# A change to a kernel

A Trainium2 kernel in Tile for eight cores. Each change is traced through the code before it is run; then its result is given, and at the end why.

## The kernel

This version passes the check below. Lines that stand in the diff are not repeated here, as marked.

~~~python
from contextlib import ExitStack
import numpy as np
from concourse import bass, mybir
from concourse.libnrt import PhysicalAddress, get_dma_mask_from_physical
from concourse.kernels.custom_comms.operand import DstId, remote_transfer
BF = mybir.dt.bfloat16
F32 = mybir.dt.float32
I32 = mybir.dt.int32
AF = mybir.ActivationFunctionType
ALU = mybir.AluOpType
AX = mybir.AxisListType
PE, ACT, DVE, POOL = (
    mybir.EngineType.PE,
    mybir.EngineType.Activation,
    mybir.EngineType.DVE,
    mybir.EngineType.Pool,
)
GROUPS = [list(range(8))]
E20 = float(np.exp(20.0))
EM20 = float(np.exp(-20.0))
SAFE = 64.0
def input_shard_spec():
    return {"L0_attn_a_x": ("core_a", ("core_b", "hbm"), None)}
class K:
    def __init__(self, tc, ins, outs):
        self.tc, self.nc, self.ins, self.out = tc, tc.nc, ins, outs[0]
    def t(self, shape, dt, name, tag=None, pool=None):
        return (pool or self.cur).tile(shape, dt, name=name, tag=tag or name)
    def ps(self, shape, dt=F32, which="mm"):
        return self.pools[which].tile(shape, dt, name=which, tag=which)
    def rsqrt(self, src, shape, name):
        nc = self.nc
        ti = self.t(shape, I32, name + "_i")
        y = self.t(shape, F32, name + "_y")
        a = self.t(shape, F32, name + "_a")
        nc.vector.tensor_scalar(ti[:], src.bitcast(I32), 1, None, ALU.logical_shift_right)
        nc.vector.tensor_scalar(y[:].bitcast(I32), ti[:], -1.0, 1597463007.0, ALU.mult, ALU.add)
        for _ in range(2):
            nc.vector.tensor_tensor(a[:], y[:], y[:], ALU.mult)
# ... lines 40 to 56 stand in the diff
        p = self.ps([128, n, 128], BF, "tr")
        for i, s in enumerate(srcs):
            nc.tensor.transpose(p[:, i], s, self.ident)
        copy(dst, p[:])
    def vcopy(self, dst, src):
# ... lines 62 to 70 stand in the diff
        tc, cc = self.tc, self.cc
        for arm in tc.SwitchCoreId([POOL], n=128):
            p = arm.pa.phys
            tr = []
            for j in (1, 2, 3):
                d = PhysicalAddress.from_phys(p ^ j)
                mask = (0x1F << (5 * (j - 1))) & get_dma_mask_from_physical(p, p ^ j)
                assert mask.bit_count() == 5
                tr.append(
                    remote_transfer(
                        dst_ids=[DstId(rid=d.rid, pnc=d.pnc)],
                        dma_engine_mask=mask,
                        remote_sem=sem.sem,
                        src=own,
                        dst=recv[j - 1],
                    )
                )
            cc.remote_dma_fused(tr)
        cc.wait_inc(sem, 15, acquire=[r for r in recv])
    def setup(self):
        nc, ins = self.nc, self.ins
        t = self.t
        x = ins["L0_attn_a_x"]
        self.xb = t([128, 4, 256], BF, "xb")
# ... lines 95 to 103 stand in the diff
        c[:, :128] = np.eye(128)
        c[:, 128:256] = np.triu(np.ones((128, 128)))
        c[0, 256:384] = 1.0
        for q in range(128):
            if q % 32 < 16:
                c[q % 16, 384 + q] = 1.0
        cst = t([128, 512], BF, "cst")
        nc.gpsimd.dma_start(cst[:], nc.inline_tensor(c, name="cst_bf")[:])
        self.ident, self.tri, self.row0 = cst[:, :128], cst[:, 128:256], cst[:, 256:384]
        self.sel16 = cst[0:16, 384:512]
        p = np.arange(128)
        f = np.zeros((128, 4), np.float32)
        f[:, 0] = (p // 16) % 2 == 0
        f[:, 1] = (p // 16) % 2 == 1
        f[:, 2] = (p // 32) % 2 == 0
        f[:, 3] = (p // 32) % 2 == 1
        cf = t([128, 4], F32, "cf")
        rm = np.zeros((8, 128, 3), np.float32)
        for r in range(8):
            for j in (1, 2, 3):
                rm[r, :, j - 1] = ((r % 4) ^ j) < (r % 4)
        self.rmask = t([128, 3], F32, "rmask")
        tab = nc.inline_tensor(rm.reshape(8 * 128, 3), name="rank_tab")
        def wload(name, key, eng, o):
            w = ins[key]
            tl = t([128, 2, w.shape[1]], BF, name)
            eng.dma_start(tl[:], w[:].rearrange("(c p) o -> p c o", p=128))
            return tl
        off = 0
        self.roff = {}
        for key in ("L0_attn_a_bqkv", "L0_attn_a_bout", "L0_ffn_b0", "L0_ffn_b1", "L0_attn_b_bqkv", "L0_attn_b_bo"):
# ... lines 135 to 141 stand in the diff
        wt = t([128, 2], BF, "wt")
        nc.scalar.dma_start(nd[:], ins["L0_attn_a_quad_nodes"][:].partition_broadcast(128))
        nc.scalar.dma_start(wt[:], ins["L0_attn_a_quad_weights"][:].partition_broadcast(128))
        nc.sync.dma_start(cf[:], nc.inline_tensor(f, name="cst_f")[:])
        om = t([128, 2, 2, 32], BF, "om")
        for r in range(2):
            nc.scalar.dma_start(
                om[:, :, r], ins["L0_attn_a_omega"][:][r].rearrange("h d m -> (h d) m").rearrange("(c p) m -> p c m", p=128)
            )
        self.Wout = wload("Wout", "L0_attn_a_Wout", nc.sync, 256)
        self.gw = wload("gw", "L0_ffn_gate_w", nc.sync, 8)
        w0 = wload("w0", "L0_ffn_w0", nc.sync, 256)
        w1 = wload("w1", "L0_ffn_w1", nc.sync, 256)
        wb = t([128, 6, 256], BF, "wb")
        nc.sync.dma_start(wb[:], ins["L0_attn_b_Wqkv"][:].rearrange("(c p) i -> p c i", p=128))
        wo = wload("wo", "L0_attn_b_Wo", nc.sync, 256)
# ... lines 158 to 180 stand in the diff
        nc.gpsimd.tensor_tensor(sqh[:], sq[:], self.expo[:, 0:2], ALU.pow)
        self.OM = t([128, 2, 2, 2, 32], BF, "OM")
        for par in range(2):
            for r in range(2):
                nc.gpsimd.tensor_scalar(
                    self.OM[:, :, par, r], om[:, :, r], sqh[:, r : r + 1], cf[:, par : par + 1], ALU.mult, ALU.mult
                )
        fs = t([128, 4], F32, "fs")
        tmp = t([128, 2], F32, "fs_t")
        for i, src in enumerate((nd, wt)):
            nc.gpsimd.tensor_tensor(tmp[:], src[:], cf[:, 2:4], ALU.mult)
            nc.gpsimd.tensor_tensor(fs[:, i : i + 1], tmp[:, 0:1], tmp[:, 1:2], ALU.add)
# ... lines 193 to 199 stand in the diff
        self.W01T = t([128, 2, 512], BF, "W01T")
        self.WbT = t([128, 2, 768], BF, "WbT")
        self.WoT = t([128, 2, 256], BF, "WoT")
        for k in range(2):
            ks = slice(128 * k, 128 * k + 128)
# ... lines 205 to 211 stand in the diff
            )
# ... lines 213 to 218 stand in the diff
        nc.vector.tensor_copy(wqs[:], wq[:])
        self.wqk = t([128, 1], F32, "wqk")
        nc.gpsimd.tensor_tensor(self.wqk[:], wqs[:, 0:1], wqs[:, 1:2], ALU.mult)
        pr = t([1, 16], F32, "wpr")
        nc.vector.tensor_tensor(pr[:], wqr[:, 0], wqr[:, 1], ALU.mult)
        mxw = t([1, 1], F32, "wmx")
        nc.vector.reduce_max(mxw[:], pr[:], axis=AX.X, apply_absolute_value=True)
        self.flag = t([1, 1], I32, "wflag")
        nc.vector.tensor_scalar(self.flag[:], mxw[:], SAFE / 16.0, None, ALU.is_gt)
    def bias(self, key, n=None, o=0):
        off = self.roff[key] + o
        return self.rows[:, off : off + n]
    def sum_squares(self, ss, qk, n, pool):
        nc = self.nc
        sqr = self.t([128, 512], F32, "sqr%d" % n)
        nc.scalar.activation(sqr[:], qk, AF.Square)
        nc.vector.reduce_sum(ss, sqr[:].rearrange("p (h d) -> p h d", d=16), axis=AX.X)
# ... lines 236 to 248 stand in the diff
                i = 2 * pair + n
                qk = self.ps([128, 512])
                self.linear(qk[:], hTs[i], self.Wqkv, "L0_attn_a_bqkv")
# ... lines 252 to 275 stand in the diff
        def feature(which, p):
            c, j = p // 4, p % 4
            rows = slice(32 * j, 32 * j + 32)
            pr = self.ps([128, 512])
            nc.tensor.matmul(
                pr[:],
                self.OM[rows, c].rearrange("p a r m -> p (a r m)"),
                qkT[rows, 2 * which + c],
                start=True,
                stop=True,
                tile_position=(32 * j, 0),
            )
            e = t([128, 512], BF, "a_e%d" % (p % 4))
# ... lines 289 to 295 stand in the diff
                    phiKt[:, p],
                    [self.phiK[p][:, 128 * i : 128 * i + 128] for i in range(4)],
                    self.vcopy if p % 2 else self.acopy,
                )
        for p in range(8):
            feature(1, p)
# ... lines 302 to 343 stand in the diff
                self.phiQ[p][:, tok],
                self.St[:, i, p],
                start=False,
                stop=True,
                skip_group_check=True,
            )
        dn = t([128, 16], F32, "a_dn%d" % i)
        nc.vector.tensor_scalar(dn[:], cx[:, :, 16], 1e-6, None, ALU.max)
        nc.vector.reciprocal(dn[:], dn[:])
        z = t([128, 256], BF, "a_z%d" % i)
        nc.vector.tensor_tensor(
            z[:].rearrange("p (h d) -> p h d", d=16),
            cx[:, :, 0:16],
            dn[:].unsqueeze(2).to_broadcast([128, 16, 16]),
            ALU.mult,
        )
# ... lines 360 to 367 stand in the diff
        for i in range(4):
            sp = self.ps([128, 8, 34], F32, "ev")
            for p in range(8):
                nc.tensor.matmul(
                    sp[:, p],
                    phiKt[:, p, i],
                    self.Va[:, i, 2 * p : 2 * p + 2].rearrange("p a d -> p (a d)"),
                    start=p == 0,
                    stop=True,
                    skip_group_check=True,
                )
            for par in range(2):
                rows = slice(64 * par, 64 * par + 64)
                dst, src = Sc[rows, i], sp[rows, :, 17 * par : 17 * par + 17]
                if i == 0:
                    nc.vector.tensor_copy(dst, src)
                else:
                    nc.vector.tensor_tensor(dst, src, Sc[rows, i - 1], ALU.add)
        rec = self.rec
        self.exchange3([rec[:, j] for j in range(3)], Sc[:, 3].rearrange("p a d -> p (a d)"), self.cc.sems[0])
        base = t([128, 136], F32, "st_base")
        nc.vector.tensor_scalar(base[:], rec[:, 0], self.rmask[:, 0:1], None, ALU.mult)
        for j in (1, 2):
            nc.vector.scalar_tensor_tensor(base[:], rec[:, j], self.rmask[:, j : j + 1], base[:], ALU.mult, ALU.add)
        b3 = base[:].rearrange("p (a d) -> p a d", d=17)
        for i in range(4):
            for par in range(2):
                rows = slice(64 * par, 64 * par + 64)
                dst = self.St[rows, i, :, 17 * par : 17 * par + 17]
                if i == 0:
# ... lines 398 to 495 stand in the diff
        rv = nc.values_load(self.flag[0:1, 0:1], min_val=0, max_val=1)
        with tc.If(rv > 0):
            for i in range(4):
                tok = slice(128 * i, 128 * i + 128)
                mxs = t([128, 16, 32], BF, "m_pad")
                nc.vector.memset(mxs[:], 0.0)
                mf = t([128, 16, 4], F32, "m_f")
                for h in range(16):
                    g, j = h // 4, h % 4
                    rows = slice(32 * j, 32 * j + 32)
                    for s in range(4):
                        sp = self.ps([128, 512])
                        nc.tensor.matmul(
                            sp[:].rearrange("p (a n) -> p a n", a=2),
                            self.QT[rows, g, tok],
                            self.KT[rows, s, :, g],
                            start=True,
                            stop=True,
                            tile_position=(32 * j, 0),
                        )
                        nc.vector.reduce_max(mf[:, h, s : s + 1], sp[:], axis=AX.X, negate=True)
                nc.vector.tensor_reduce(mxs[:, :, 16], mf[:], axis=AX.X, op=ALU.min)
                mT = self.ps([128, 4, 128], BF, "tr")
                flat = mxs[:].rearrange("p h d -> p (h d)")
                for g in range(4):
                    nc.tensor.transpose(mT[:, g], flat[:, 128 * g : 128 * g + 128], self.ident)
                nc.vector.tensor_tensor(self.QT[:, :, tok], self.QT[:, :, tok], mT[:], ALU.add)
    def attention(self):
        nc, tc, t = self.nc, self.tc, self.t
        own, theirs = (0, 1), (2, 4, 6, 3, 5, 7)
        flat = []
        self.last = {}
        for phase, kbs in enumerate((own, theirs)):
            for half in range(2):
                for gp in range(2):
                    items = [(phase, half, gp, kbp, 2 * gp + gg, j) for kbp in kbs for gg in range(2) for j in range(4)]
                    flat += items
                    self.last[items[-1]] = kbs[0]
        first = {0: own[0], 1: theirs[0]}
# ... lines 535 to 543 stand in the diff
            sp = self.sp.tile([128, 3, 2, 256], F32, name="sc", tag="sc")
            S[u] = sp
            for kk in range(2):
                for b, (phase, half, gp, kbp, g, j) in enumerate(chunks[u]):
                    rows = slice(32 * j, 32 * j + 32)
                    nc.tensor.matmul(
                        sp[:, b, kk],
                        self.KT[rows, kbp // 2, kbp % 2, g, 128 * kk : 128 * kk + 128],
                        self.QT[rows, g, 256 * half : 256 * half + 256],
                        start=True,
                        stop=True,
                        tile_position=(32 * j, 0),
                        skip_group_check=True,
                    )
        def expo(u):
            n = len(chunks[u])
            p = self.pbuf.tile([128, 3, 2, 256], BF, name="pe", tag="pe")
            P[u] = p
            nc.scalar.activation(p[:, 0:n], S[u][:, 0:n], AF.Exp)
        def pv(u):
            p = P[u]
            for kk in range(2):
                for b, it in enumerate(chunks[u]):
                    phase, half, gp, kbp, g, j = it
                    key = (phase, half, gp)
                    if key not in zb:
                        zb[key] = self.zp.tile([128, 2, 256], F32, name="zacc", tag="zacc")
                    gg = g % 2
                    nc.tensor.matmul(
                        zb[key][32 * j : 32 * j + 32, gg],
                        self.Vp[:, kbp // 2, 2 * (kbp % 2) + kk, 4 * g + j],
                        p[:, b, kk],
                        start=kbp == first[phase] and kk == 0 and gg == 0,
                        stop=kk == 1,
                        tile_position=(0, 32 * j),
                        skip_group_check=True,
                    )
            for it in chunks[u]:
                if it in self.last:
                    phase, half, gp = it[:3]
                    if phase == 0:
                        nc.vector.tensor_copy(zo[:, half, gp], zb[it[:3]][:])
                    else:
                        nc.vector.tensor_tensor(
                            self.zs[half][:, 2 * gp : 2 * gp + 2], zb[it[:3]][:], zo[:, half, gp], ALU.add
                        )
                        if (half, gp) == (0, 1):
                            self.epilogue(0)
        N = len(chunks)
        scores(0)
        scores(1)
        for u in range(N):
            expo(u)
            if u + 2 < N:
                scores(u + 2)
            pv(u)
    def epilogue(self, half):
        nc, t = self.nc, self.t
        tiles = [2 * half, 2 * half + 1]
        x3 = t([128, 2, 256], F32, "x3")
        zs = self.zs[half]
        for n, i in enumerate(tiles):
            zt = self.ps([128, 16, 32], BF, "tr")
            for g in range(4):
                nc.tensor.transpose(
                    zt[:, 4 * g : 4 * g + 4].rearrange("p h d -> p (h d)"), zs[:, g, 128 * n : 128 * n + 128], self.ident
                )
            rc = t([128, 16], F32, "e_rc%d" % n)
            nc.vector.reciprocal(rc[:], zt[:, :, 16])
            zn = t([128, 256], BF, "e_zn%d" % n)
            nc.vector.tensor_tensor(
                zn[:].rearrange("p (h d) -> p h d", d=16),
                zt[:, :, 0:16],
                rc[:].unsqueeze(2).to_broadcast([128, 16, 16]),
                ALU.mult,
            )
            zT = t([128, 2, 128], BF, "e_zT%d" % n)
            self.transpose_to(zT[:], [zn[:, 0:128], zn[:, 128:256]], self.vcopy)
            o = self.ps([128, 256], F32, "ev")
# ... lines 623 to 629 stand in the diff
        ev, cc, recv = self.ev[half], self.cc, self.cc.sems[3 + half]
        inc = cc.remote_dma_broadcast_einops(
            ev[:].rearrange("p r t d -> p r (t d)"),
            xo[:].rearrange("p t d -> p (t d)"),
            remote_sem=recv,
            repeat="R p f -> S p R f",
        )
        cc.wait_inc(recv, inc, acquire=[ev[:]])
        dst = self.out[:].flatten_outer_dims().rearrange("(r h t p) d -> h p r t d", r=8, h=2, t=2)
        for r in range(8):
            nc.sync.dma_start(dst[half][:, r], ev[:, r])
def kernel(tc, ins, outs):
    k = K(tc, ins, outs)
    with tc.sbuf_pool(name="sb", bufs=1) as sb:
        k.sb = k.cur = sb
        k.KV = k.t([128, 4, 2, 1536], BF, "KV")
        k.KT = k.KV[:, :, :, 0:1024].rearrange("p s a (g n) -> p s a g n", g=4)
        k.Vc = k.KV[:, :, :, 1024:1536].rearrange("p s a (t d) -> p s a t d", t=2)
        k.rec = k.t([128, 3, 136], F32, "st_rec")
        k.ev = [k.t([128, 8, 2, 256], BF, "ev%d" % h) for h in range(2)]
        shared = [k.KV[:, 1:4], k.rec[:], k.ev[0][:], k.ev[1][:]]
        with tc.collective(replica_groups=GROUPS, shared_outs=shared, sems=5) as cc:
            k.cc = cc
            with ExitStack() as stack:
                run(k, tc, sb, stack)
def three_pools(k, tc, st):
    k.pools = {
        n: st.enter_context(tc.psum_pool(name=n, bufs=b, reuse_waits="tile")) for n, b in (("mm", 4), ("tr", 2), ("ev", 2))
    }
def run(k, tc, sb, stack):
    with ExitStack() as st:
        three_pools(k, tc, st)
        k.setup()
# ... lines 663 to 690 stand in the diff
    k.cur = at
    with tc.psum_pool(name="sc", bufs=2, reuse_waits="tile") as sp, tc.psum_pool(
        name="z", bufs=1, reuse_waits="tile"
    ) as zp, tc.psum_pool(name="mi", bufs=1, reuse_waits="tile") as mi, tc.sbuf_pool(name="pb", bufs=4) as pbuf:
        k.sp, k.zp, k.pbuf = sp, zp, pbuf
        k.pools = dict.fromkeys(("mm", "tr", "ev"), OneTag(mi))
        k.attention()
    with ExitStack() as st:
        three_pools(k, tc, st)
        k.epilogue(1)
class OneTag:
    def __init__(self, pool):
        self.pool = pool
    def tile(self, shape, dt, name, tag):
        return self.pool.tile(shape, dt, name=name, tag="mi")
~~~

## The check

Each version is built for the chip and then run in the instruction-level simulator with its race detector on. The run must end, and the outputs must be finite and agree with the reference within bounds. A version can fail by a data race, a semaphore race, a deadlock, NaN or inf, wrong values, a read of memory that it has not written, or a refusal by the build. The simulator fills memory that was never written with NaN and refuses most reads of bytes that still belong to an earlier tile. Tile gives a tile its slot at its first write; tiles of one tag take their slots in the order in which the code first writes them, while other ready work may be reordered; a deadlock over slots is found when the kernel is built.

## Change 1, to the kernel above

~~~diff
--- before.py
+++ after.py
@@ -40,17 +40,21 @@
             nc.vector.scalar_tensor_tensor(a[:], src, -0.5, a[:], ALU.mult, ALU.mult)
             nc.vector.scalar_tensor_tensor(y[:], a[:], 1.5, y[:], ALU.add, ALU.mult)
         return y
-    def layernorm(self, x, name, eng=None):
-        nc = self.nc
-        st = self.t([128, 6], F32, name + "_st")
-        mv = self.t([128, 2], F32, name + "_mv")
-        rs = self.t([128, 1], F32, name + "_rs")
-        nc.vector.bn_stats(st[:], x)
-        nc.vector.bn_aggr(mv[:], st[:])
-        nc.gpsimd.tensor_scalar(rs[:], mv[:, 1:2], 1e-5, None, ALU.add)
-        nc.gpsimd.tensor_tensor(rs[:], rs[:], self.expo[:, 2:3], ALU.pow)
+    def stats(self, xs, name):
+        nc, n = self.nc, len(xs)
+        st = self.t([128, n, 6], F32, name + "_st")
+        mv = self.t([128, n, 2], F32, name + "_mv")
+        rs = self.t([128, n], F32, name + "_rs")
+        for i, x in enumerate(xs):
+            nc.vector.bn_stats(st[:, i], x)
+            nc.vector.bn_aggr(mv[:, i], st[:, i])
+        nc.gpsimd.tensor_scalar(rs[:], mv[:, :, 1], 1e-5, 1.0, ALU.add, ALU.mult)
+        nc.gpsimd.tensor_tensor(rs[:], rs[:], self.expo[:, 2 : 2 + n], ALU.pow)
+        return mv, rs
+    def layernorm(self, x, name, stat_of=None):
+        mv, rs = self.stats([x if stat_of is None else stat_of], name)
         h = self.t([128, 256], BF, name + "_h")
-        (eng or nc.vector).tensor_scalar(h[:], x, mv[:, 0:1], rs[:], ALU.subtract, ALU.mult)
+        self.nc.vector.tensor_scalar(h[:], x, mv[:, 0, 0:1], rs[:, 0:1], ALU.subtract, ALU.mult)
         return h
     def transpose_to(self, dst, srcs, copy):
         nc, n = self.nc, len(srcs)
@@ -62,9 +66,11 @@
         self.nc.vector.tensor_copy(dst, src)
     def acopy(self, dst, src):
         self.nc.scalar.copy(dst, src)
-    def linear(self, dst, hT, w, key, o=0):
+    def linear(self, dst, hT, w, key, o=0, res=None):
         nc, n = self.nc, dst.shape[-1]
         nc.tensor.matmul(dst, self.row0, self.bias(key, n, o), start=True, stop=False)
+        if res is not None:
+            nc.tensor.matmul(dst, self.ident, res, start=False, stop=False)
         for k in range(2):
             nc.tensor.matmul(dst, hT[:, k], w[:, k, o : o + n], start=False, stop=k == 1)
     def exchange3(self, recv, own, sem):
@@ -95,9 +101,9 @@
         xr = x[:].flatten_outer_dims().rearrange("(t p) d -> p t d", p=128)
         for i in range(4):
             (nc.sync if i % 2 == 0 else nc.scalar).dma_start(self.xb[:, i], xr[:, i])
-        self.expo = t([128, 3], F32, "expo")
+        self.expo = t([128, 4], F32, "expo")
         nc.vector.memset(self.expo[:, 0:2], 0.5)
-        nc.vector.memset(self.expo[:, 2:3], -0.5)
+        nc.vector.memset(self.expo[:, 2:4], -0.5)
         self.rows = t([128, 2560], BF, "rows")
         nc.vector.memset(self.rows[:], 0.0)
         c = np.zeros((128, 4 * 128), np.float32)
@@ -135,7 +141,8 @@
             b = ins[key]
             n = b.shape[0]
             self.roff[key] = off
-            nc.gpsimd.dma_start(self.rows[0:1, off : off + n], b[:].unsqueeze(0))
+            if off == 0:
+                nc.gpsimd.dma_start(self.rows[0:1, 0:n], b[:].unsqueeze(0))
             off += n
         self.Wqkv = wload("Wqkv", "L0_attn_a_Wqkv", nc.sync, 768)
         nd = t([128, 2], BF, "nd")
@@ -158,23 +165,18 @@
         wqc = t([16, 2], BF, "wqc")
         wqr = t([1, 2, 16], BF, "wqr")
         for i, key in enumerate(("L0_attn_b_wq", "L0_attn_b_wk")):
-            nc.gpsimd.dma_start(wqr[:, i], ins[key][:].unsqueeze(0))
-            nc.gpsimd.dma_start(wqc[:, i : i + 1], ins[key][:].unsqueeze(1))
+            nc.sync.dma_start(wqr[:, i], ins[key][:].unsqueeze(0))
+            nc.sync.dma_start(wqc[:, i : i + 1], ins[key][:].unsqueeze(1))
+        for key, o in self.roff.items():
+            if o:
+                nc.sync.dma_start(self.rows[0:1, o : o + ins[key].shape[0]], ins[key][:].unsqueeze(0))
         pid = nc.sync.partition_id()
         nc.sync.dma_start(self.rmask[:], tab[bass.ds(pid * 128, 128), :])
-        self.Va = t([128, 4, 16, 17], BF, "Va")
-        nc.gpsimd.memset(self.Va[:, :, :, 16:17], 1.0)
-        self.St = t([128, 4, 8, 34], BF, "St")
-        nc.gpsimd.memset(self.St[:], 0.0)
-        self.pads = []
-        for i in range(4):
-            qp = t([128, 32, 32], BF, "b_pad%d" % i)
-            nc.gpsimd.memset(qp[:, 0:16, 16:32], 0.0)
-            nc.gpsimd.memset(qp[:, 16:32, 16:32], 1.0)
-            self.pads.append(qp)
-        self.Vp = t([128, 4, 4, 16, 32], BF, "Vp")
-        for j in range(4):
-            nc.gpsimd.memset(self.Vp[:, j, :, :, 16:32], 1.0)
+        self.raw = (nd, wt, cf, om)
+        self.raw_w = (w0, w1, wb, wo, wqc, wqr)
+    def setup_features(self):
+        nc, t = self.nc, self.t
+        nd, wt, cf, om = self.raw
         sq = t([128, 2], F32, "sq")
         sqh = t([128, 2], F32, "sqh")
         nc.vector.tensor_scalar(sq[:], nd[:], 0.0, 2.0, ALU.max, ALU.mult)
@@ -193,7 +195,21 @@
         nc.gpsimd.tensor_scalar(fs[:, 2:3], fs[:, 0:1], -1.0, None, ALU.mult)
         nc.gpsimd.tensor_scalar(fs[:, 3:4], fs[:, 1:2], 0.0, 1.0 / 32.0, ALU.max, ALU.mult)
         self.neg_s, self.F = fs[:, 2:3], fs[:, 3:4]
-        self.raw_w = (w0, w1, wb, wo, wqc, wqr)
+    def setup_pads(self):
+        nc, t = self.nc, self.t
+        self.Va = t([128, 4, 16, 17], BF, "Va")
+        nc.gpsimd.memset(self.Va[:, :, :, 16:17], 1.0)
+        self.St = t([128, 4, 8, 34], BF, "St")
+        nc.gpsimd.memset(self.St[:], 0.0)
+        self.pads = []
+        for i in range(4):
+            qp = t([128, 32, 32], BF, "b_pad%d" % i)
+            nc.gpsimd.memset(qp[:, 0:16, 16:32], 0.0)
+            nc.gpsimd.memset(qp[:, 16:32, 16:32], 1.0)
+            self.pads.append(qp)
+        self.Vp = t([128, 4, 4, 16, 32], BF, "Vp", pool=self.sb)
+        for j in range(4):
+            nc.gpsimd.memset(self.Vp[:, j, :, :, 16:32], 1.0)
     def setup_weights(self):
         nc, t = self.nc, self.t
         w0, w1, wb, wo, wqc, wqr = self.raw_w
@@ -205,7 +221,7 @@
             self.transpose_to(
                 self.W01T[:, k].rearrange("p (n q) -> p n q", q=128),
                 [w0[:, 0, ks], w0[:, 1, ks], w1[:, 0, ks], w1[:, 1, ks]],
-                self.acopy,
+                lambda d, s: nc.scalar.mul(d, s, 0.5),
             )
             self.transpose_to(
                 self.WbT[:, k].rearrange("p (n q) -> p n q", q=128), [wb[:, c, ks] for c in range(6)], self.acopy
@@ -213,6 +229,8 @@
             self.transpose_to(
                 self.WoT[:, k].rearrange("p (n q) -> p n q", q=128), [wo[:, 0, ks], wo[:, 1, ks]], self.acopy
             )
+        b0 = self.roff["L0_ffn_b0"]
+        nc.vector.tensor_scalar(self.rows[:, b0 : b0 + 512], self.rows[:, b0 : b0 + 512], 0.5, None, ALU.mult)
         wq = self.ps([128, 2], F32, "ev")
         nc.tensor.matmul(wq[:], self.sel16, wqc[:], start=True, stop=True)
         wqs = t([128, 2], F32, "wqs")
@@ -236,13 +254,18 @@
     def stage_a_features(self):
         nc, t = self.nc, self.t
         qkT = t([128, 4, 512], BF, "qkT")
-        hs = [self.layernorm(self.xb[:, i], "ln1%d" % i) for i in range(4)]
-        hTs = []
+        hTs, qks = [], []
+        ms = [self.stats([self.xb[:, i], self.xb[:, i + 1]], "ln1%d" % i) for i in (0, 2)]
+        self.setup_features()
+        self.setup_pads()
         for i in range(4):
+            mv, rs = ms[i // 2]
+            h = t([128, 256], BF, "ln1h%d" % i)
+            n = i % 2
+            nc.vector.tensor_scalar(h[:], self.xb[:, i], mv[:, n, 0:1], rs[:, n : n + 1], ALU.subtract, ALU.mult)
             hT = t([128, 2, 128], BF, "a_hT%d" % i)
-            self.transpose_to(hT[:], [hs[i][:, 0:128], hs[i][:, 128:256]], self.vcopy)
+            self.transpose_to(hT[:], [h[:, 0:128], h[:, 128:256]], self.acopy if i % 2 else self.vcopy)
             hTs.append(hT)
-        qks, rns = [], []
         for pair in range(2):
             ss = t([128, 2, 32], F32, "a_ss%d" % pair)
             for n in range(2):
@@ -252,24 +275,25 @@
                 self.sum_squares(ss[:, n], qk[:], i % 2, i % 2)
                 qks.append(qk)
             nc.vector.tensor_scalar(ss[:], ss[:], 1e-24, None, ALU.max)
-            rns.append(self.rsqrt(ss[:], [128, 2, 32], "a_rn%d" % pair))
+            rn = self.rsqrt(ss[:], [128, 2, 32], "a_rn%d" % pair)
+            for n in range(2):
+                i = 2 * pair + n
+                qn = t([128, 512], BF, "a_qn%d" % i)
+                nc.vector.tensor_tensor(
+                    qn[:].rearrange("p (h d) -> p h d", d=16),
+                    qks[i][:].rearrange("p (h d) -> p h d", d=16),
+                    rn[:, n].unsqueeze(2).to_broadcast([128, 32, 16]),
+                    ALU.mult,
+                )
+                self.transpose_to(
+                    qkT[:, :, 128 * i : 128 * i + 128],
+                    [qn[:, 128 * c : 128 * c + 128] for c in range(4)],
+                    self.vcopy if i % 2 else self.acopy,
+                )
         for i in range(4):
             v = self.ps([128, 256], F32, "ev")
             self.linear(v[:], hTs[i], self.Wqkv, "L0_attn_a_bqkv", 512)
             nc.scalar.copy(self.Va[:, i, :, 0:16], v[:].rearrange("p (h d) -> p h d", d=16))
-        for i in range(4):
-            qn = t([128, 512], BF, "a_qn%d" % i)
-            nc.vector.tensor_tensor(
-                qn[:].rearrange("p (h d) -> p h d", d=16),
-                qks[i][:].rearrange("p (h d) -> p h d", d=16),
-                rns[i // 2][:, i % 2].unsqueeze(2).to_broadcast([128, 32, 16]),
-                ALU.mult,
-            )
-            self.transpose_to(
-                qkT[:, :, 128 * i : 128 * i + 128],
-                [qn[:, 128 * c : 128 * c + 128] for c in range(4)],
-                self.vcopy if i % 2 else self.acopy,
-            )
         self.phiQ = [t([128, 512], BF, "phiQ%d" % p) for p in range(8)]
         self.phiK = [t([128, 512], BF, "phiK%d" % p) for p in range(8)]
         phiKt = t([128, 8, 4, 128], BF, "phiKt")
@@ -289,7 +313,7 @@
             nc.scalar.activation(e[:], pr[:], AF.Exp, bias=self.neg_s)
             if which == 0:
                 nc.vector.tensor_scalar(e[:], e[:], E20, EM20, ALU.min, ALU.max)
-                nc.gpsimd.tensor_scalar(self.phiQ[p][:], e[:], self.F, None, ALU.mult)
+                nc.gpsimd.tensor_scalar(self.phiQ[p][:], e[:], self.F, 1.0, ALU.mult, ALU.mult)
             else:
                 nc.vector.tensor_scalar(self.phiK[p][:], e[:], E20, EM20, ALU.min, ALU.max)
                 self.transpose_to(
@@ -302,42 +326,43 @@
         self.states(phiKt)
         for p in range(8):
             feature(0, p)
-    def diagonal(self, i):
+            if p % 4 == 3:
+                for i in range(4):
+                    for par in range(2):
+                        self.diagonal(i, p // 4, par)
+    def diagonal(self, i, hh, par):
         nc = self.nc
         tok = slice(128 * i, 128 * i + 128)
-        sT = self.t([128, 16, 128], BF, "sT%d" % i)
-        for quad in range(4):
-            par, hh = quad % 2, quad // 2
-            rows = slice(64 * par, 64 * par + 64)
-            sp = self.ps([128, 4, 128])
-            for q in range(4):
-                p = 4 * hh + q
-                nc.tensor.matmul(
-                    sp[:, q],
-                    self.phiK[p][rows, tok],
-                    self.phiQ[p][rows, tok],
-                    start=True,
-                    stop=True,
-                    tile_position=(64 * par, 0),
-                    skip_group_check=True,
-                )
-            dst = sT[:, 4 * quad : 4 * quad + 4]
-            if quad % 2 == 0:
-                nc.vector.tensor_tensor(dst, sp[:], self.tri.unsqueeze(1).to_broadcast([128, 4, 128]), ALU.mult)
-            else:
-                nc.scalar.copy(dst, sp[:])
-                nc.gpsimd.affine_select(
-                    dst, dst, pattern=[[0, 4], [1, 128]], compare_op=ALU.is_ge, fill=0.0, base=0, channel_multiplier=-1
-                )
-        return sT
-    def context(self, i, sT):
+        rows = slice(64 * par, 64 * par + 64)
+        sp = self.ps([128, 4, 128])
+        for q in range(4):
+            p = 4 * hh + q
+            nc.tensor.matmul(
+                sp[:, q],
+                self.phiK[p][rows, tok],
+                self.phiQ[p][rows, tok],
+                start=True,
+                stop=True,
+                tile_position=(64 * par, 0),
+                skip_group_check=True,
+            )
+        quad = 2 * hh + par
+        dst = self.sT[i][:, 4 * quad : 4 * quad + 4]
+        if par == 0:
+            nc.vector.tensor_tensor(dst, sp[:], self.tri.unsqueeze(1).to_broadcast([128, 4, 128]), ALU.mult)
+        else:
+            nc.scalar.copy(dst, sp[:])
+            nc.gpsimd.affine_select(
+                dst, dst, pattern=[[0, 4], [1, 128]], compare_op=ALU.is_ge, fill=0.0, base=0, channel_multiplier=-1
+            )
+    def context(self, i):
         nc, t = self.nc, self.t
         tok = slice(128 * i, 128 * i + 128)
         cx = self.ps([128, 16, 17], F32, "ev")
         for h in range(16):
             p, par = h // 2, h % 2
             slot = 4 * (2 * (p // 4) + par) + p % 4
-            nc.tensor.matmul(cx[:, h], sT[:, slot], self.Va[:, i, h], start=h == 0, stop=False, skip_group_check=True)
+            nc.tensor.matmul(cx[:, h], self.sT[i][:, slot], self.Va[:, i, h], start=h == 0, stop=False, skip_group_check=True)
         for p in range(8):
             nc.tensor.matmul(
                 cx[:, 2 * p : 2 * p + 2].rearrange("p a d -> p (a d)"),
@@ -360,8 +385,9 @@
         zT = t([128, 2, 128], BF, "a_zT%d" % i)
         self.transpose_to(zT[:], [z[:, 0:128], z[:, 128:256]], self.acopy)
         o = self.ps([128, 256], F32, "ev")
-        self.linear(o[:], zT, self.Wout, "L0_attn_a_bout")
-        nc.vector.tensor_tensor(self.x1[:, i], o[:], self.xb[:, i], ALU.add)
+        self.linear(o[:], zT, self.Wout, "L0_attn_a_bout", res=self.xb[:, i])
+        nc.scalar.copy(self.x1[:, i], o[:])
+        return o
     def states(self, phiKt):
         nc, t = self.nc, self.t
         Sc = t([128, 4, 8, 17], F32, "Sc")
@@ -398,98 +424,83 @@
                     nc.vector.tensor_copy(dst, b3[rows])
                 else:
                     nc.vector.tensor_tensor(dst, Sc[rows, i - 1], b3[rows], ALU.add)
-    def ffn(self, xs, outs, name):
-        nc, t, n = self.nc, self.t, len(xs)
-        hTs = []
-        for i in range(n):
-            h = self.layernorm(xs[i], "%s_ln%d" % (name, i))
-            hT = t([128, 2, 128], BF, "%s_hT%d" % (name, i))
-            self.transpose_to(hT[:], [h[:, 0:128], h[:, 128:256]], self.acopy)
-            hTs.append(hT)
-        lg = self.ps([128, n, 8], F32, "ev")
-        for i in range(n):
-            for k in range(2):
-                nc.tensor.matmul(
-                    lg[:, i], hTs[i][:, k], self.gw[:, k], start=i == 0 and k == 0, stop=k == 1, skip_group_check=True
-                )
-        mx = t([128, n], F32, name + "_mx")
-        d = t([128, n, 8], F32, name + "_d")
-        e = t([128, n, 8], F32, name + "_e")
-        sm = t([128, n], F32, name + "_sm")
-        gt = t([128, n, 8], F32, name + "_gt")
-        ct = t([128, n], F32, name + "_ct")
-        g = t([128, 2, n], F32, name + "_g")
-        nc.vector.reduce_max(mx[:], lg[:], axis=AX.X)
-        nc.vector.tensor_tensor(d[:], lg[:], mx[:].unsqueeze(2).to_broadcast([128, n, 8]), ALU.subtract)
-        nc.scalar.activation(e[:], d[:], AF.Exp)
-        nc.vector.tensor_tensor(gt[:], d[:], d[:, :, 1:2].to_broadcast([128, n, 8]), ALU.is_gt)
-        nc.vector.reduce_sum(ct[:], gt[:], axis=AX.X)
-        nc.vector.tensor_tensor(gt[:, :, 0], d[:, :, 0], d[:, :, 1], ALU.is_equal)
-        nc.vector.tensor_tensor(ct[:], ct[:], gt[:, :, 0], ALU.add)
-        nc.vector.reduce_sum(sm[:], e[:], axis=AX.X)
-        nc.vector.tensor_scalar(sm[:], sm[:], 2.0, None, ALU.mult)
+    def ffn_in(self, x, name, stat_of=None):
+        nc, t = self.nc, self.t
+        h = self.layernorm(x, name + "_ln", stat_of)
+        hT = t([128, 2, 128], BF, name + "_hT")
+        self.transpose_to(hT[:], [h[:, 0:128], h[:, 128:256]], self.acopy)
+        lg = self.ps([128, 8], F32, "ev")
+        for k in range(2):
+            nc.tensor.matmul(lg[:], hT[:, k], self.gw[:, k], start=k == 0, stop=k == 1)
+        f = self.ps([128, 512])
+        self.linear(f[:], hT, self.W01T, "L0_ffn_b0")
+        mx = t([128, 2], F32, name + "_mx")
+        e = t([128, 8], F32, name + "_e")
+        sm = t([128, 1], F32, name + "_sm")
+        gt = t([128, 8], F32, name + "_gt")
+        ct = t([128, 2], F32, name + "_ct")
+        g = t([128, 3], F32, name + "_g")
+        nc.vector.reduce_max(mx[:, 0:1], lg[:], axis=AX.X)
+        nc.vector.tensor_scalar(mx[:, 1:2], mx[:, 0:1], -1.0, None, ALU.mult)
+        nc.scalar.activation(e[:], lg[:], AF.Exp, bias=mx[:, 1:2], accum_out=sm[:])
+        th = t([128, 512], F32, name + "_th")
+        nc.scalar.activation(th[:], f[:], AF.Tanh)
+        ls = t([128, 2], F32, name + "_ls")
+        nc.vector.tensor_copy(ls[:], lg[:, 0:2])
+        nc.vector.tensor_scalar(gt[:], lg[:], ls[:, 1:2], None, ALU.is_gt)
+        nc.vector.reduce_sum(ct[:, 0:1], gt[:], axis=AX.X)
+        nc.vector.scalar_tensor_tensor(ct[:, 1:2], ls[:, 0:1], ls[:, 1:2], ct[:, 0:1], ALU.is_equal, ALU.add)
         nc.vector.reciprocal(sm[:], sm[:])
-        nc.vector.scalar_tensor_tensor(g[:, 0], d[:, :, 0], 0.0, sm[:], ALU.is_ge, ALU.mult)
-        nc.vector.scalar_tensor_tensor(g[:, 1], ct[:], 1.0, sm[:], ALU.is_equal, ALU.mult)
-        nc.vector.tensor_tensor(g[:, 1], g[:, 1], e[:, :, 1], ALU.mult)
-        for i in range(n):
-            f = self.ps([128, 512])
-            self.linear(f[:], hTs[i], self.W01T, "L0_ffn_b0")
-            th = t([128, 512], F32, "f_th%d" % (i % 2))
-            nc.scalar.activation(th[:], f[:], AF.Tanh, scale=0.5)
-            nc.vector.scalar_tensor_tensor(th[:], th[:], 1.0, f[:], ALU.add, ALU.mult)
-            y = t([128, 256], F32, "f_y%d" % (i % 2))
-            nc.vector.scalar_tensor_tensor(y[:], th[:, 0:256], g[:, 0, i : i + 1], xs[i], ALU.mult, ALU.add)
-            nc.vector.scalar_tensor_tensor(outs[i], th[:, 256:512], g[:, 1, i : i + 1], y[:], ALU.mult, ALU.add)
-    def qkv_b(self, half):
-        nc, t = self.nc, self.t
-        tiles = [2 * half, 2 * half + 1]
-        ss = t([128, 2, 32], F32, "b_ss%d" % half)
-        hTs, qks = [], []
-        for i in tiles:
-            h = self.layernorm(self.x2[:, i], "ln3%d" % i)
-            hT = t([128, 2, 128], BF, "b_hT%d" % i)
-            self.transpose_to(hT[:], [h[:, 0:128], h[:, 128:256]], self.acopy)
-            hTs.append(hT)
-        for n, i in enumerate(tiles):
-            qk = self.ps([128, 512])
-            self.linear(qk[:], hTs[n], self.WbT, "L0_attn_b_bqkv")
-            self.sum_squares(ss[:, n], qk[:], n, n)
-            qks.append(qk)
+        nc.vector.scalar_tensor_tensor(g[:, 0:1], ls[:, 0:1], mx[:, 0:1], sm[:], ALU.is_ge, ALU.mult)
+        nc.vector.scalar_tensor_tensor(g[:, 2:3], ct[:, 1:2], 1.0, sm[:], ALU.is_equal, ALU.mult)
+        nc.vector.tensor_tensor(g[:, 1:2], g[:, 2:3], e[:, 1:2], ALU.mult)
+        return th, f, g
+    def ffn_out(self, x, out, name, state):
+        nc, t = self.nc, self.t
+        th, f, g = state
+        nc.vector.scalar_tensor_tensor(th[:], th[:], 1.0, f[:], ALU.add, ALU.mult)
+        y = t([128, 256], F32, name + "_y")
+        nc.vector.scalar_tensor_tensor(y[:], th[:, 0:256], g[:, 0:1], x, ALU.mult, ALU.add)
+        nc.vector.scalar_tensor_tensor(out, th[:, 256:512], g[:, 1:2], y[:], ALU.mult, ALU.add)
+    def qkv_in(self, i):
+        nc, t = self.nc, self.t
+        h = self.layernorm(self.x2[:, i], "ln3%d" % i)
+        hT = t([128, 2, 128], BF, "b_hT%d" % i)
+        self.transpose_to(hT[:], [h[:, 0:128], h[:, 128:256]], self.acopy)
+        qk = self.ps([128, 512])
+        self.linear(qk[:], hT, self.WbT, "L0_attn_b_bqkv")
+        ss = t([128, 32], F32, "b_ss%d" % i)
+        self.sum_squares(ss[:], qk[:], i % 2, i % 2)
+        v = self.ps([128, 256], F32, "ev")
+        self.linear(v[:], hT, self.WbT, "L0_attn_b_bqkv", 512)
+        vh = v[:].rearrange("p (h d) -> p h d", d=16)
+        nc.scalar.copy(self.Vc[:, 0, i // 2, i % 2], v[:])
+        nc.scalar.copy(self.Vp[:, 0, i, :, 0:16], vh)
+        return qk, ss
+    def qkv_out(self, i, state):
+        nc, t = self.nc, self.t
+        qk, ss = state
         nc.vector.tensor_scalar(ss[:], ss[:], 1.0 / 16.0, 1e-6, ALU.mult, ALU.add)
-        rn = self.rsqrt(ss[:], [128, 2, 32], "b_rn%d" % half)
-        for n, i in enumerate(tiles):
-            v = self.ps([128, 256], F32, "ev")
-            self.linear(v[:], hTs[n], self.WbT, "L0_attn_b_bqkv", 512)
-            nc.scalar.copy(self.Vc[:, 0, half, n], v[:])
-        for n, i in enumerate(tiles):
-            qp = self.pads[i]
-            nc.vector.tensor_tensor(
-                qp[:, :, 0:16],
-                qks[n][:].rearrange("p (h d) -> p h d", d=16),
-                rn[:, n].unsqueeze(2).to_broadcast([128, 32, 16]),
-                ALU.mult,
-            )
-            flat = qp[:].rearrange("p h d -> p (h d)")
-            self.transpose_to(
-                self.KT[:, 0, half, :, 128 * n : 128 * n + 128],
-                [flat[:, 512 + 128 * g : 640 + 128 * g] for g in range(4)],
-                self.acopy,
-            )
-        for n, i in enumerate(tiles):
-            flat = self.pads[i][:].rearrange("p h d -> p (h d)")
-            self.transpose_to(
-                self.QT[:, :, 128 * i : 128 * i + 128],
-                [flat[:, 128 * g : 128 * g + 128] for g in range(4)],
-                lambda d, s: nc.vector.tensor_scalar(d, s, self.wqk[:], None, ALU.mult),
-            )
-    def expand_v(self, j, half):
-        self.nc.gpsimd.tensor_copy(
-            self.Vp[:, j, 2 * half : 2 * half + 2, :, 0:16],
-            self.Vc[:, j, half].rearrange("p t (h d) -> p t h d", d=16),
+        rn = self.rsqrt(ss[:], [128, 32], "b_rn%d" % i)
+        qp = self.pads[i]
+        nc.vector.tensor_tensor(
+            qp[:, :, 0:16],
+            qk[:].rearrange("p (h d) -> p h d", d=16),
+            rn[:].unsqueeze(2).to_broadcast([128, 32, 16]),
+            ALU.mult,
+        )
+        flat = qp[:].rearrange("p h d -> p (h d)")
+        self.transpose_to(
+            self.KT[:, 0, i // 2, :, 128 * (i % 2) : 128 * (i % 2) + 128],
+            [flat[:, 512 + 128 * g : 640 + 128 * g] for g in range(4)],
+            self.acopy,
+        )
+        self.transpose_to(
+            self.QT[:, :, 128 * i : 128 * i + 128],
+            [flat[:, 128 * g : 128 * g + 128] for g in range(4)],
+            lambda d, s: nc.scalar.activation(d, s, AF.Copy, scale=self.wqk[:]),
         )
     def share_kv(self, half):
-        self.expand_v(0, half)
         self.exchange3([self.KV[:, j, half] for j in (1, 2, 3)], self.KV[:, 0, half], self.cc.sems[1 + half])
     def true_max(self):
         nc, tc, t = self.nc, self.tc, self.t
@@ -535,9 +546,11 @@
         zb = {}
         self.zs = [t([128, 4, 256], BF, "zs%d" % h) for h in range(2)]
         zo = t([128, 2, 2, 2, 256], F32, "zo")
-        for half in range(2):
-            for j in (1, 2, 3):
-                self.expand_v(j, half)
+        for j in (1, 2, 3):
+            nc.vector.tensor_copy(
+                self.Vp[:, j, :, :, 0:16].rearrange("p (a t) h d -> p a t h d", a=2),
+                self.Vc[:, j].rearrange("p a t (h d) -> p a t h d", d=16),
+            )
         chunks = [flat[i : i + 3] for i in range(0, len(flat), 3)]
         S, P = {}, {}
         def scores(u):
@@ -623,7 +636,9 @@
             self.linear(o[:], zT, self.WoT, "L0_attn_b_bo")
             nc.vector.tensor_tensor(x3[:, n], o[:], self.x2[:, i], ALU.add)
         xo = t([128, 2, 256], BF, "xo%d" % half)
-        self.ffn([x3[:, n] for n in range(2)], [xo[:, n] for n in range(2)], "f2%d" % half)
+        sf = [self.ffn_in(x3[:, n], "f2%d%d" % (half, n)) for n in range(2)]
+        for n in range(2):
+            self.ffn_out(x3[:, n], xo[:, n], "f2%d%d" % (half, n), sf[n])
         self.send_out(half, xo)
     def send_out(self, half, xo):
         nc, tc = self.nc, self.tc
@@ -663,28 +678,33 @@
         k.x1 = k.t([128, 4, 256], F32, "x1")
         k.x2 = k.t([128, 4, 256], F32, "x2")
         k.QT = k.t([128, 4, 512], BF, "QT")
-        def ffn1(half):
-            tiles = [2 * half, 2 * half + 1]
-            k.ffn([k.x1[:, i] for i in tiles], [k.x2[:, i] for i in tiles], "f1%d" % half)
         with tc.sbuf_pool(name="sa", bufs=1) as sa:
             k.cur = sa
+            k.sT = [k.t([128, 16, 128], BF, "sT%d" % i) for i in range(4)]
             k.stage_a_features()
             k.cur = sb
             k.setup_weights()
             k.cur = sa
-            sT = [k.diagonal(i) for i in range(4)]
-            k.context(0, sT[0])
-            k.context(1, sT[1])
+            stt = [[None] * 4 for _ in range(5)]
+            def stage(s, i):
+                name = "f1%d" % i
+                if s == 0:
+                    stt[0][i] = k.context(i)
+                elif s == 1:
+                    stt[1][i] = k.ffn_in(k.x1[:, i], name, stt[0][i][:])
+                elif s == 2:
+                    k.ffn_out(k.x1[:, i], k.x2[:, i], name, stt[1][i])
+                elif s == 3:
+                    stt[3][i] = k.qkv_in(i)
+                else:
+                    k.qkv_out(i, stt[3][i])
+            for step in range(8):
+                for i in range(4):
+                    if 0 <= step - i < 5:
+                        stage(step - i, i)
+                if step == 6:
+                    k.share_kv(0)
             k.cur = sb
-            ffn1(0)
-            k.cur = sa
-            k.context(2, sT[2])
-            k.context(3, sT[3])
-            k.cur = sb
-        k.qkv_b(0)
-        ffn1(1)
-        k.share_kv(0)
-        k.qkv_b(1)
         k.share_kv(1)
         k.true_max()
     at = stack.enter_context(tc.sbuf_pool(name="at", bufs=1))
~~~

### Trace

1. Hunks in order.
- `layernorm` splits into `stats` (tiles `_st`, `_mv`, `_rs` for n inputs) plus a thin `layernorm` with `stat_of`.
- `linear` gains `res`. `expo` grows to 4 columns.
- Biases other than the first, and wq/wk, move from gpsimd to sync DMAs.
- Setup splits into `setup_features` and `setup_pads`, run with `cur = sa`; `Vp` stays in `sb`.
- `W01T` and the 512 columns of `rows` from `b0` are halved.
- Stage A normalises q/k per pair; `diagonal` is issued by halves from the feature loop, writing `self.sT`.
- `context` adds the residual on PE and returns PSUM tile `o`.
- `ffn` becomes `ffn_in`/`ffn_out`, `qkv_b` becomes `qkv_in`/`qkv_out`. `expand_v` goes.
- `epilogue` calls both `ffn_in` before any `ffn_out`. `run` becomes an 8-step pipeline.

2. `stats`. For n=2, `mv[:, :, 1]` is [128,2] and `self.expo[:, 2 : 2 + n]` reads columns 2 and 3, both set by `memset(self.expo[:, 2:4], -0.5)`. For n=1 only column 2 is read. GpSimd touches SBUF only. Callers use `mv[:, n, 0:1]` and `rs[:, n : n + 1]`, with n=i%2 and `ms[i // 2]`: tile 3 takes pair 1, entry 1. Correct.

3. Bias DMAs. Offsets are 0, 768, 1024, 1280, 1536, 2304, ending at 2560, the width of `rows`. The first DMA writes 0:768; the loop covers the five with `o` nonzero. Can sync carry them? The Trainium skill's DMA page says a cast needs SWDGE. `rows`, `wqr`, `wqc` are BF, so a float32 source would be refused. Weights, `xb` and the quadrature nodes already go to BF tiles through sync and scalar DMAs, so those inputs are bf16. The bias and wq/wk dtypes are not printed; bf16 is likely, and a small doubt remains.

4. The 0.5 factors. Old: f=x, th=tanh(x/2), (th+1)f = 2·silu, with `sm` doubled before the reciprocal. New: f=x/2 from halved weights and halved biases, `Tanh` without scale gives tanh(x/2), and (th+1)f = silu, with `sm` not doubled. They agree. The bias slice 1024:1536 is b0 and b1, contiguous. It is scaled once, after its DMAs and before any FFN `linear`, and halving in bf16 is exact. The epilogue uses the same `W01T`.

5. Gate. `e = exp(lg - mx)`, and its sum goes to `sm` through `accum_out`. `ls` is an exact fp32 copy of `lg[:, 0:2]`. `ct1 = (l0 == l1) + count(lg > l1)`, as before. `g0 = (l0 >= mx)*sm`, where e0 would be 1. `g1 = (ct == 1)*sm*e1`. Every pointer scalar is an SBUF [128,1], and each DVE instruction has at most one PSUM tensor.

6. Residual. `ident.T @ xb[:, i]` is [128,256] in bf16, added with `start=False` between the row matmul that starts the group and the weight matmuls. The sum equals the old add. Then `scalar.copy(self.x1...)` and `bn_stats` both read `o`: could ACT and DVE collide in one bank? Tile serialises same-bank accesses by two engines within a tensor, so they are ordered. The same closes `lg`, read by ACT Exp and DVE.

7. `sa` lifetime. `Va`, `St`, `pads`, `OM`, `fs` are read in stage A, `context` and `qkv_out`, all inside the `sa` block. `Vp`, read in attention, has `pool=self.sb`. `wqk`, `W01T`, `WbT`, `WoT` are created with `cur = sb`. `x1`, `x2`, `QT` are in `sb`. `sT` is created before `stage_a_features`. No late read of a freed tile.

8. Space, in bytes per partition. `sb`: KV 24576, rec 1632, ev 16384, xb 2048, rows 5120, cst 1024, loaded weights 10272, Vp 16384, transposed weights 6144, x1/x2/QT 12288, small tiles about 700: about 96600. `sa`: sT 16384, qkT 4096, phiQ/phiK/phiKt 24576, pads 8192, Va/St 4352, a_e 4096, sqr 4096, qn 4096, ln1h and a_hT 4096, a_z and a_zT 4096, Sc and base 2720, f1 th 8192 and y 4096, f1 h/hT 4096, ln3 h/hT 4096, rsqrt tiles 3072, other small tiles about 3900: about 108200. The total is near 204800, against about 208 KiB. It fits with about 8 KiB left.

9. Diagonals. At p=3, hh=0 needs phiQ 0..3; at p=7, hh=1 needs 4..7. phiK is complete earlier. `quad = 2*hh+par` fills slots 4·quad..+3, and `context` reads slot 4(2(p//4)+par)+p%4. They match. All 16 slots of each `sT[i]` are written.

10. Pipeline order. Step 1: ffn_in(0), context(1). Step 4: qkv_out(0), qkv_in(1), ffn_out(2), ffn_in(3). Step 7: qkv_out(3). Every stage follows its predecessor by one step. `share_kv(0)` after step 6 needs tiles 0 and 1, finished at steps 4 and 5; `share_kv(1)` needs tiles 2 and 3, finished at 6 and 7. KT columns and `Vc[:, 0, i // 2, i % 2]` cover all 1536 elements of each half.

11. Slots of `ev` (2): cx0, o0, lg0, cx1, o1, lg1, cx2, o2, v0, lg2, cx3, o3. Does lg0 wait on its own producer? It takes cx0's slot, free once z is made. cx1 needs o0's readers, the x1 copy and the statistics, neither of which waits on cx1. v0 sits beside o2; lg2 follows. No cycle. Slots of `mm` (4): f0, f1, qk0, f2, qk1, f3...; at step 4, qk1 and f3 stay live while f2 and qk0 drain. At most three or so are held. In stage A a pair's two qk tiles are consumed before the next pair.

12. Epilogue(0) inside attention has one slot, tag `mi`. Order: hT transpose 0, lg0, f0, hT transpose 1, lg1, f1. f0 waits for lg0's readers, traced after f0's matmuls: `reduce_max`, Exp, the `ls` copy and `gt`. Do any need f0? No, and they become ready work. Transpose 1 waits for f0's last reader, `scalar_tensor_tensor(th[:], th[:], 1.0, f[:]...)` in ffn_out(0), traced later. It needs only th0 and f0, so it can be scheduled first. th tiles have distinct names per tile. No cycle of dependences.

13. V expansion. `Vp[:, j, :, :, 0:16]` split (a t) is [128,2,2,16,16]; `Vc[:, j]` split (h d) has the same shape. That is four free dims, within the 4-D tensor layout, with the partition in dim 0. Local `Vp[:, 0, i, :, 0:16]` comes from `v` by ACT for every i. The remote blocks are read after both `acquire` lists of `exchange3`.

14. QT copy: ACT Copy with `scale=self.wqk[:]`, a [128,1] F32 written in `setup_weights`. The ScalarE page allows a per-partition pointer scale. Its PSUM input and SBUF output are legal.

15. Weighing. No definite fault was found. The riskiest new access is the single `mi` slot held by f0 across `ffn_in` of the next tile; it is closed by ffn_out(0)'s reader depending on nothing from tile 1. Lesser doubts are the bias dtype on sync and the SBUF margin. The forecast is a pass.

Verdict before the run: it passes the check (chance of passing: 77 in 100).

### Result

The version passed the check.

## Why change 1 passed

A near version deadlocked:

~~~text
concourse.bass_interp.DeadlockException: Deadlock detected!
Tile sc_2541 (needed by I-2542, InstMatmult from kernel.py::562) is waiting for a slot of tag 'sc' (without tag= or offset=, a tile's tag is its name) of pool 'sc' (bufs=2); all of that tag's slots are held by sc_2525, sc_2532.
If the tiles on a line above must be live at the same time, raise bufs= for their tag or give some of them another tag.
Core 0, ins I-1547, BassTilePoolBoundary (release boundary of pool sa) from kernel.py::681 deadlocked waiting for instruction I-2810, InstMatmult from kernel.py::585 to complete in instruction I-1547
[cut]
~~~

From that version to this one:

~~~diff
--- before.py
+++ after.py
@@ -208,5 +208,5 @@
             nc.gpsimd.memset(qp[:, 16:32, 16:32], 1.0)
             self.pads.append(qp)
-        self.Vp = t([128, 4, 4, 16, 32], BF, "Vp")
+        self.Vp = t([128, 4, 4, 16, 32], BF, "Vp", pool=self.sb)
         for j in range(4):
             nc.gpsimd.memset(self.Vp[:, j, :, :, 16:32], 1.0)
~~~

The version holds because `Vp` outlives pool `sa`. `setup_pads` now runs inside `stage_a_features` with `k.cur = sa`, so a plain `t(...)` would put `Vp` in `sa`. Yet `pv` in `attention` reads `self.Vp[:, kbp // 2, 2 * (kbp % 2) + kk, 4 * g + j]` long after that `with` block has ended. `pool=self.sb` keeps the tile in the outer pool. `Va`, `St` and the pads may stay in `sa`, since their printed readers all stand inside the block.

The near version lacks only that argument. Its message reports I-1547, the release boundary of pool `sa`, waiting for I-2810, an `InstMatmult`; in the printed code the `pv` matmul stands 23 lines below the `scores` matmul, which the message puts at line 562, so line 585 is the `pv` matmul, which reads `Vp`. That matmul needs exponentials of the score tiles, issued after the boundary. The score tile `sc_2541` in turn finds both slots of `sc` held by `sc_2525` and `sc_2532`. The message does not print the remaining links; likely attention work is held behind the boundary, which closes the cycle. More `bufs` for `sc` would not move that boundary.

The rule that a pool's release boundary waits for the accessors of its tiles comes from the message. The line that decides which boundary `Vp` belongs to is in the code. In the kernel before change 1, the same allocation without `pool=` was made in `setup`, traced before `sa` was opened and `k.cur = sa` was set.

On a chip. No chip run of this version is shown, and a pass in the simulator leaves that open.

The trace in hindsight. The forecast was right. Step 7 decided it: it named `Vp`, its reader in attention and `pool=self.sb`. It framed the risk as a "late read of a freed tile"; the near run shows a deadlock at the pool's release boundary. Step 15 ranked the `mi` slot as riskiest; no near run tests that.

Step 11 is false in "At most three or so are held": f2, qk0, qk1 and f3 can hold all four `mm` slots at once, since later work may be issued before the older readers finish.

Step 8 leaves out of `sb` the tiles `m_pad` (1024 bytes) and `m_f` (256 bytes), which `true_max` makes with `k.cur = sb`; by its own figures a little under 7 KiB is left, not about 8.

Step 3 rested on unprinted input dtypes, step 12 on the scheduler moving a later reader forward. The pass settles both for this build, and that the space fits.

To carry over. When a change moves a tile's allocation into a function that runs under another current pool, list every later reader of that tile and check that each stands before the pool closes. A reader past the close can deadlock at the release boundary.
